# A change to a kernel

A Trainium2 kernel in raw Bass. Each change is traced through the code before it is run; then its result is given, and at the end why.

## The inputs

The reference program's inputs, by name, type and shape:

~~~text
L0_attn_x: float32 [4, 256, 256]
L0_attn_q_kernel: float32 [16, 256, 128]
L0_attn_kv_kernel: float32 [2, 8, 256, 128]
L0_attn_out_kernel: float32 [16, 128, 256]
L0_attn_q_norm_scale: float32 [128]
L0_attn_k_norm_scale: float32 [128]
L0_ffn_w_gate: float32 [256, 1024]
L0_ffn_w_up: float32 [256, 1024]
L0_ffn_w_down: float32 [1024, 256]
L1_attn_W_K: float32 [16, 128, 256]
L1_attn_W_Q: float32 [16, 128, 256]
L1_attn_W_V: float32 [16, 128, 256]
L1_attn_W_O: float32 [256, 2048]
L1_ffn_W1: float32 [1024, 256]
L1_ffn_W2: float32 [256, 1024]
L1_ffn_W3: float32 [1024, 256]
~~~

## The kernel

This version passes the check below. Parts that the changes do not touch are left out, as marked.

~~~python
from contextlib import ExitStack
import concourse.bass as bass
from concourse import mybir
F32 = mybir.dt.float32
F32R = mybir.dt.float32r
U8, U16 = mybir.dt.uint8, mybir.dt.uint16
ALU = mybir.AluOpType
ACT = mybir.ActivationFunctionType
P = 128
D = 256
NC = D // P
TOK = 1024
TILES = TOK // P
DH = 128
PAIRS = 8
UNITS = 8 * PAIRS
HID = 1024
LN_EPS = 1e-5
RMS_EPS = 1e-6
# ... lines 20 to 23 left out
WA = (1024, 1536)
WA_FFN = 2048
WB = 512
# ... lines 27 to 32 left out
SPLIT_SCORES = 8
HI_HI, HI_LO, LO_HI = (0, 0), (0, 1), (1, 0)
PASSES = (HI_HI, HI_LO, LO_HI)
def live(it, c):
    return it is not None or 0 <= c < UNITS
def need(eng, sem, it, c, per=1):
    if it is not None:
        eng.wait_ge(sem, it * (LOOP_STEP * per) + max(c, 1))
    elif c > 0:
        eng.wait_ge(sem, c)
# ... lines 43 to 47 left out
def in_parts(L, it, m):
    return it is not None or FIRST_SPLIT[L] <= m < SPLIT_VALUES
def build(nc, x_in, wa, wax, wb, wdown0, w2t, consts, scales, out):
    with ExitStack() as ctx:
        def sb(name, shape, dt=F32):
            return ctx.enter_context(nc.sbuf_tensor(name, shape, dt))
        def sem(name):
            return ctx.enter_context(nc.semaphore(name))
        bank = [ctx.enter_context(nc.psum_tensor(f"bank{i}", [P, 512], F32)) for i in range(8)]
        S_BANK, PJ_BANK, TQ_BANK, PT_BANK, O_BANK, OP_BANK = 0, 2, 4, 5, 6, 7
        x = sb("x", [P, TILES, D])
        xT = [sb("xT_hi", [P, NC, TOK], F32R), sb("xT_lo", [P, NC, TOK], F32R)]
        xn = sb("xn", [P, 4, D])
        raw_a = sb("raw_a", [P, 2, 1536])
        a_w = [[sb(f"a_{part}{s}", [P, WA_FFN], F32R) for part in ("hi", "lo")] for s in range(2)]
        b_w = [[sb(f"b_{part}{s}", [P, WB_FFN], F32R) for part in ("hi", "lo")] for s in range(2)]
        with ExitStack() as whole:
# ... lines 65 to 69 left out
            v = sb1("v", [P, 2, TILES, 2 * DH])
            qk = sb1("qk", [P, 4, TOK])
        k_gate = sb("k_gate", [P, 2, 512], F32R)
        sb("hid_last_first", [P, 1024])
        k_last = sb("k_last", [P, 2, 512], F32R)
        sb("raw_b_first0", [P, 512])
        k_raw0 = sb("k_raw0", [P, 512], F32R)
        sb("raw_b_first1", [P, 512])
# ... lines 78 to 84 stand in the diff
        def q_part(part, hh):
            return q_parts[:, 2 * hh + part, :]
# ... lines 87 to 93 stand in the diff
        probs = sb("probs", [P, 4, 384])
        probs_t = sb("probs_t", [P, 2, 384])
        negmax = sb("negmax", [P, 2, 2])
        rowsum = sb("rowsum", [P, 16, 2])
        rinv = sb("rinv", [P, 16, 2])
        sumsq = sb("sumsq", [P, 2, 3])
        meansq = sb("meansq", [P, 2, 3])
        rms_r = sb("rms_r", [P, TILES, 3])
        cst = sb("cst", [P, 1536])
        scl = sb("scl", [P, 4, DH])
        ident = cst[:, 0:128]
        mask = [cst[:, 768:1152], cst[:, 1152:1536]]
        cos_c = cst[:, 256:512].rearrange("p (i d) -> p i d", i=2)
        sin_c = cst[:, 512:768].rearrange("p (i d) -> p i d", i=2)
# ... lines 108 to 113 stand in the diff
        ln_r = sb("ln_r", [P, TILES])
        hid = qk[:, :, :].rearrange("p (b h) t -> p b (h t)", b=2).rearrange("p b (j t) -> p b j t", j=4)
        mag = v[:, 0, :, :].rearrange("p t d -> p (t d)").rearrange("p (j t) -> p j t", j=4)
        hid_late = [v[:, 1, :, :].rearrange("p t d -> p (t d)").rearrange("p (j t) -> p j t", j=4),
                    last]
        hid_last = hid_late[1]
# ... lines 120 to 129 left out
        with ExitStack() as first_layer:
# ... lines 131 to 134 left out
            cos_t = sb0("cos_t", [P, 2, 3, DH])
            sin_t = sb0("sin_t", [P, 2, 3, DH])
        v_early = sb("v_early", [P, 2, 2, 512], F32R)
        turned = [turned0, sb("turned1", [P, 2, 2, 256], F32R)]
        def v_part(L, part, slot, e):
            if L == 0:
                return b_w[slot][part][:, WB + e * DH:WB + (e + 1) * DH]
            if e < 2:
                return v_early[:, slot, part, e * D:(e + 1) * D]
            return b_w[slot][part][:, WB + (e - 2) * D:WB + (e - 1) * D]
        w2_b = work[:, 0:8 * D].rearrange("p (a d) -> p a d", d=D)
        s_x = [sem(f"x_loaded{i}") for i in range(4)]
        s_ident, s_rope, s_mask = sem("identity_loaded"), sem("rotation_loaded"), sem("masks_loaded")
        s_scl, s_w2 = sem("scales_loaded"), sem("w2_loaded")
        s_zero, s_half, s_scq = (sem(n) for n in ("zero_set", "half_set", "qscale_made"))
        s_sin, s_cos, s_second = (sem(n) for n in ("sin_made", "cos_made", "second_head_tables"))
# ... lines 151 to 157 stand in the diff
        fnames = ("whi", "w", "gate", "up", "silu", "h", "abs", "cmp", "hs", "hi", "lo", "whi2", "w2", "down", "xadd")
        ff = [{n: sem(f"F{f}_{n}") for n in fnames} for f in range(2)]
        s_late, s_late_hi, s_late_lo = (sem("late_columns_" + n) for n in ("loaded", "high", "low"))
        s_bf, s_hadmm, s_hadev = (sem(n) for n in ("butterfly", "had_product", "w2_made"))
        s_out = sem("stored")
        def ffn_pieces(f):
# ... lines 164 to 166 left out
            ps = first + late[1] if f == 0 else late[0] + late[1] + first
            if f == 1:
                ps += [(f"b{s}", s, c, c) for s in range(2) for c in (0, 512)]
            return ps
        pieces = [ffn_pieces(f) for f in range(2)]
        POOL_PIECES = 2
        def pieces_until(f, last):
            return max(i + 1 for i, p in enumerate(pieces[f]) if p[0] == last)
# ... lines 175 to 185 left out
        def ln_dve_ve(dve, st, t):
            dve.wait_ge(ln["mv"], 8 * st + t + 1)
            nc.vector.tensor_scalar(ln_ve[:, t:t + 1], ln_mv[:, t, 1:2], LN_EPS, None, ALU.add).then_inc(ln["ve"], 1)
# ... lines 189 to 192 left out
        def ln_dve_stats_two(dve, st, t):
# ... lines 194 to 197 left out
            nc.vector.tensor_scalar(ln_ve[:, t:t + 2].unsqueeze(2), ln_mv[:, t:t + 2, 1:2], LN_EPS, None,
                                    ALU.add).then_inc(ln["ve"], 2)
# ... lines 200 to 206 left out
        def ln_dve_scale(dve, st, t):
# ... lines 208 to 211 left out
            nc.vector.tensor_scalar(xn[:, t % 4, :], x[:, t, :], ln_mv[:, t, 0:1], ln_r[:, t:t + 1],
                                    ALU.subtract, ALU.mult).then_inc(ln["xn"], 1)
        def ln_pe(pe, st, t, bk):
            i = 8 * st + t
            pe.wait_ge(ln["xn"], i + 1)
            for c in range(NC):
                mm = pe.transpose(bank[bk][:, c * P:(c + 1) * P], xn[:, t % 4, c * P:(c + 1) * P], ident)
            mm.then_inc(ln["turned"], 1)
        def ln_act(act, st, t, bk):
            i = 8 * st + t
            act.wait_ge(ln["turned"], i + 1)
            src = bank[bk][:, 0:D].rearrange("p (c t) -> p c t", c=NC)
            nc.scalar.copy(xT[0][:, :, t * P:(t + 1) * P], src).then_inc(ln["hi"], 1)
        def ln_dve_lo(dve, st, t, bk):
            i = 8 * st + t
            dve.wait_ge(ln["hi"], i + 1)
            src = bank[bk][:, 0:D].rearrange("p (c t) -> p c t", c=NC)
            nc.vector.tensor_tensor(xT[1][:, :, t * P:(t + 1) * P], src, xT[0][:, :, t * P:(t + 1) * P].bitcast(F32),
                                    ALU.subtract).then_inc(ln["lo"], 1)
        def output_bank(m):
# ... lines 232 to 269 stand in the diff
            if live(it, m):
                t, slot = m % 8, (m // 8) % 2
                need(pe, s["elo"], it, m - t % 2 + 2)
                if t == 0:
                    need_pairs(pe, s["b"], it, 4 * (m // 8 + 1), 4)
                if m == SECOND_OUTPUT_FROM:
                    pe.wait_ge(s["rot" if L == 0 else "qkev"], UNITS - 1)
                    if L == 1:
                        pe.wait_ge(s["qklo"], UNITS - 1 - SPLIT_SCORES)
                    if L == 0:
                        pe.wait_ge(s["vlo"], (UNITS - FIRST_SPLIT[0]) // 2)
                elif m == SECOND_OUTPUT_TQ:
# ... lines 282 to 287 stand in the diff
                    need(pe, s["opadd"], it, m)
                for h in range(2):
                    for i, (l, r) in enumerate(PASSES):
                        mm = pe.matmul(output_bank(m)[:, h * D:(h + 1) * D], enc[l][:, h, t * P:(t + 1) * P],
                                       b_w[slot][r][:, h * D:(h + 1) * D], start=i == 0, stop=i == 2)
                mm.then_inc(s["op"], 1)
        def pe_turn_probs(pe, L, it, c):
            s = at[L]
            m = c - 2
            if live(it, m):
                need(pe, s["exp"], it, 2 * m + 2, 2)
                need(pe, s["ptev"], it, m)
                if it is not None or m > FIRST_SPLIT[L]:
                    need(pe, s["ptlo"], it, (m if it is not None else min(m, SPLIT_VALUES)) - FIRST_SPLIT[L])
                for j in range(3):
                    mm = pe.transpose(bank[PT_BANK][:, j * P:(j + 1) * P], probs[:, m % 4, j * P:(j + 1) * P], ident)
                mm.then_inc(s["pt"], 1)
        def pe_values(pe, L, it, c):
            s = at[L]
            m = c - 3
            if live(it, m):
                u = m % 8
                b, hh = u // 2, u % 2
                vc = 0 if L == 0 else hh * DH
                need(pe, s["ptev"], it, m + 1)
                need(pe, s["vev"], it, m - hh + 2)
                need(pe, s["elo"], it, m)
                if in_parts(L, it, m):
                    need(pe, s["ptlo"], it, m + 1 - FIRST_SPLIT[L])
                    need_pairs(pe, s["vlo"], it, (m - hh + 2 - FIRST_SPLIT[L]) // 2, 4)
                    for i, (l, r) in enumerate(PASSES):
                        pe.matmul(bank[O_BANK][:, 0:256], v_part(L, l, m // 8 % 2, b)[:, vc:vc + DH], turned[L][:, r, m % 2, :],
                                  start=i == 0, stop=False, skip_group_check=True)
                else:
                    pe.matmul(bank[O_BANK][:, 0:256], v_plain(L, m // 8 % 2, 2 * b)[:, vc:vc + DH], probs_t[:, m % 2, 0:256],
                              start=True, stop=False, skip_group_check=True)
                pe.matmul(bank[O_BANK][:, 128:256], v_plain(L, m // 8 % 2, 2 * b + 1)[:, vc:vc + DH], probs_t[:, m % 2, 256:384],
                          start=False, stop=True, skip_group_check=True).then_inc(s["pv"], 1)
        def pe_turn_heads(pe, L, it, c):
            s = at[L]
            if L == 0:
                m = c + 3
# ... lines 330 to 335 stand in the diff
        def pe_slot(pe, L, it, c):
            s = at[L]
            if c >= TAIL_SLOT:
                pe_turn_probs(pe, L, it, c)
                pe_output(pe, L, it, c)
# ... lines 341 to 344 left out
            if not (L == 1 and it is None and c < 2):
                pe_scores(pe, L, it, c)
            m = c + 5
            if live(it, m):
                t, slot = m % 8, (m // 8) % 2
                if t == 0:
                    if it is None and m == 0:
                        if L == 1:
                            pe.wait_ge(s["a0"], 4)
                    else:
                        need_pairs(pe, s["a"], it, 4 * (m // 8), 4)
                if it is None and m < 8 and (L == 1 or m >= 2):
                    ready = m + 1 if L == 0 else 4 * (m // 4 + 1)
                    pe.wait_ge(ln["lo"], 16 * L + ready)
                ps = bank[PJ_BANK + m % 2]
                if L == 0:
                    need(pe, s["rot"], it, m - 1)
                    if m % 2 == 0 and (it is not None or m - 2 >= FIRST_SPLIT[0]):
                        need_pairs(pe, s["vlo"], it, (m - FIRST_SPLIT[0]) // 2, 4)
                    order = [(g, p) for g in range(NC) for p in PASSES]
                    if it is None and m < 2:
                        order = [(g, p) for p in PASSES for g in range(NC)]
                    for i, (g, (l, r)) in enumerate(order):
                        if it is None and m < 2 and g == 0:
                            for part, sem in (((l, r) == HI_HI, s["a0hi"]), ((l, r) == HI_LO, s["a0"])):
                                if part:
                                    pe.wait_ge(sem, 1)
                            pe.wait_ge(ln["lo" if l else "hi"], m + 1)
                        mm = pe.matmul(ps[:, :], xT[l][:, g, t * P:(t + 1) * P], a_w[slot][r][:, g * 512:(g + 1) * 512],
                                       start=i == 0, stop=i == 5)
                else:
# ... lines 376 to 379 left out
                    for i, (g, (l, r)) in enumerate([(g, p) for g in range(NC) for p in PASSES]):
                        mm = pe.matmul(ps[:, :], a_w[slot][l][:, g * 768 + w * P:g * 768 + (w + 1) * P],
                                       xT[r][:, g, half * 512:(half + 1) * 512], start=i == 0, stop=i == 5)
                mm.then_inc(s["proj"], 1)
            pe_output(pe, L, it, c)
            if L == 1:
                m = c + 5
                if live(it, m):
                    t, slot = m % 8, (m // 8) % 2
                    if it is None and m < 8:
                        pe.wait_ge(ln["lo"], 16 + 4 * (m // 4 + 1))
                    need(pe, s["vev"], it, m)
                    need_pairs(pe, s["vlo"], it, (m + 1) // 2, 4)
                    for i, (g, (l, r)) in enumerate([(g, p) for g in range(NC) for p in PASSES]):
                        mm = pe.matmul(bank[TQ_BANK][:, 0:D], xT[l][:, g, t * P:(t + 1) * P],
                                       a_w[slot][r][:, g * 768 + 512:(g + 1) * 768], start=i == 0, stop=i == 5)
                    mm.then_inc(s["vproj"], 1)
# ... lines 397 to 401 left out
        def act_turned(act, L, it, m):
            s = at[L]
            if live(it, m):
                need(act, s["pt"], it, m + 1)
                need(act, s["pv"], it, m - 1)
                if in_parts(L, it, m):
                    nc.scalar.copy(turned[L][:, 0, m % 2, :], bank[PT_BANK][:, 0:256])
                    nc.scalar.copy(probs_t[:, m % 2, 256:384], bank[PT_BANK][:, 256:384]).then_inc(s["ptev"], 1)
                else:
                    nc.scalar.copy(probs_t[:, m % 2, :], bank[PT_BANK][:, 0:384]).then_inc(s["ptev"], 1)
        def act_slot(act, L, it, c):
# ... lines 413 to 416 left out
            if live(it, m):
                u = m % 8
                b, hh = u // 2, u % 2
                need(act, s["pv"], it, m + 1)
                need(act, s["op"], it, m - hh - 6)
                nc.scalar.copy(enc[0][:, hh, b * D:(b + 1) * D], bank[O_BANK][:, 0:D]).then_inc(s["ehi"], 1)
            m = c + 4
            if live(it, m):
                t = m % 8
                need(act, s["proj"], it, m + 1)
                if L == 0:
# ... lines 428 to 438 stand in the diff
                    if it is None and m == 0:
                        act.wait_ge(ff[0]["down"], 8)
                    src = bank[PJ_BANK + m % 2][:, :].rearrange("p (b s d) -> p s b d", b=2, s=2)
                    dst = qk1[:, :, w, half * D:(half + 1) * D].rearrange("p s (b d) -> p s b d", b=2)
                    if it is None and m < SPLIT_SCORES:
                        nc.scalar.copy(dst, src).then_inc(s["qkev"], 1)
                    else:
                        nc.scalar.copy(dst[:, 0, :, :], src[:, 0, :, :])
                        if w % 2 == 0:
                            hi = q_part(0, w // 2)[:, half * D:(half + 1) * D].rearrange("p (b d) -> p b d", b=2)
                            nc.scalar.copy(hi, src[:, 1, :, :]).then_inc(s["qkev"], 1)
                        else:
                            nc.scalar.copy(k_part(0, w // 2, half), bank[PJ_BANK + m % 2][:, :]).then_inc(s["qkev"], 1)
                    if it is None and m == 3:
# ... lines 453 to 456 left out
                    if it is None and m == 0:
                        act.wait_ge(ff[0]["cmp"], 12)
                    elif it is None and m == 8:
                        act.wait_ge(ff[0]["down"], 12)
                    src = bank[TQ_BANK][:, 0:D]
                    if t % 2 == 0 and m // 8 % 2 == 0:
                        nc.scalar.copy(v_part(1, 0, m // 8 % 2, t // 2), src).then_inc(s["vev"], 1)
                    else:
                        if t % 2 == 0:
                            nc.scalar.copy(v_part(1, 0, m // 8 % 2, t // 2), src)
                        nc.scalar.copy(v_plain(1, m // 8 % 2, t), src).then_inc(s["vev"], 1)
            if L == 0:
                m = c + 2
                if live(it, m):
# ... lines 471 to 478 stand in the diff
                act_turned(act, L, it, c - 2)
            if live(it, c):
                need(act, s["pt"], it, c - 3)
                for r, (c0, c1) in enumerate(((0, 128), (128, 384))):
                    need(act, s["max"], it, 2 * c + 1 + r, 2)
                    nc.scalar.activation(probs[:, c % 4, c0:c1], scores[:, c % 2, c0:c1], ACT.Exp,
                                         bias=negmax[:, c % 2, r:r + 1], scale=-1.0,
                                         accum_out=rowsum[:, c % 16, r:r + 1]).then_inc(s["exp"], 1)
# ... lines 487 to 492 left out
        def dve_residual(dve, L, it, c, hh):
            s, m = at[L], c - 7
            if live(it, m):
                if hh == 0:
# ... lines 497 to 500 left out
                u, r = (m - m % 2 + hh) % 16, m % 2
                nc.vector.scalar_tensor_tensor(out=x[:, m % 8, :], in0=output_bank(m)[:, hh * D:(hh + 1) * D],
                                               scalar=rinv[:, u, r:r + 1], in1=x[:, m % 8, :], op0=ALU.mult,
                                               op1=ALU.add).then_inc(s["opadd" if hh else "opadd0"], 1)
        def dve_enc_lo(dve, L, it, c):
            s, m = at[L], c - 4
            if live(it, m):
                w = m % 8
                need(dve, s["ehi"], it, m + 1)
                dst = slice((w // 2) * D, (w // 2 + 1) * D)
                nc.vector.tensor_tensor(enc[1][:, w % 2, dst], bank[O_BANK][:, 0:D], enc[0][:, w % 2, dst].bitcast(F32),
                                        ALU.subtract).then_inc(s["elo"], 1)
        def dve_turned_lo(dve, L, it, m):
            s = at[L]
            if live(it, m) and in_parts(L, it, m):
                need(dve, s["ptev"], it, m + 1)
                nc.vector.tensor_tensor(turned[L][:, 1, m % 2, :], bank[PT_BANK][:, 0:256], turned[L][:, 0, m % 2, :].bitcast(F32),
                                        ALU.subtract).then_inc(s["ptlo"], 1)
        def dve_scores_wait(dve, L, it, c):
            s = at[L]
            if live(it, c):
                need(dve, s["scores"], it, c + 1)
                need(dve, s["exp"], it, 2 * c - 2, 2)
                if L == 0:
                    need(dve, s["rp"], it, c - c % 2 + 2)
        def dve_maxima(dve, L, it, c):
            s = at[L]
            if live(it, c):
                b, hh = c % 8 // 2, c % 2
                for r, (c0, c1) in enumerate(((0, 128), (128, 384))):
                    scale = rms_r[:, 2 * b + r, hh:hh + 1] if L == 0 else -float(DH) ** -0.5
# ... lines 532 to 537 stand in the diff
                dve_residual(dve, L, it, c, 0)
                dve_rinv(dve, L, it, c)
                dve_residual(dve, L, it, c, 1)
                dve_turned_lo(dve, L, it, c - 3)
# ... lines 542 to 549 stand in the diff
                    dve_scores_wait(dve, L, it, c)
                    dve_maxima(dve, L, it, c)
                    dve_rinv(dve, L, it, c)
                return
            m = c + 4
            if live(it, m):
                t = m % 8
                if L == 1 and (it is not None or m >= SPLIT_SCORES):
                    need(dve, s["qkev"], it, m + 1)
                    half, w = t // 4, t % 4
                    if w % 2 == 0:
                        cs = slice(half * D, (half + 1) * D)
                        parts = [q_part(i, w // 2)[:, cs].rearrange("p (b d) -> p b d", b=2) for i in range(2)]
                        src = bank[PJ_BANK + m % 2][:, :].rearrange("p (b s d) -> p s b d", b=2, s=2)[:, 1, :, :]
                    else:
                        parts = [k_part(i, w // 2, half) for i in range(2)]
                        src = bank[PJ_BANK + m % 2][:, :]
                    nc.vector.tensor_tensor(parts[1], src, parts[0].bitcast(F32), ALU.subtract).then_inc(s["qklo"], 1)
                if L == 1 and t % 2 == 0:
                    need(dve, s["vev"], it, m + 1)
                    nc.vector.tensor_tensor(v_part(1, 1, m // 8 % 2, t // 2), bank[TQ_BANK][:, 0:D],
                                            v_part(1, 0, m // 8 % 2, t // 2).bitcast(F32), ALU.subtract).then_inc(s["vlo"], 1)
                if L == 0:
                    ps = bank[PJ_BANK + m % 2]
                    need(dve, s["vev"], it, m + 1)
# ... lines 575 to 584 stand in the diff
                        ps[:, 0:384].rearrange("p (a h d) -> p a h d", a=3, h=2)[:, :, ::-1, :],
                        sin_t[:, t % 2, :, :].rearrange("p a (h d) -> p a h d", h=2), ALU.mult).then_inc(s["rot"], 1)
                    if t % 2 == 0 and (it is not None or m >= FIRST_SPLIT[0]):
                        nc.vector.tensor_tensor(v_part(0, 1, m // 8 % 2, t // 2), ps[:, 384:512],
                                                v_part(0, 0, m // 8 % 2, t // 2).bitcast(F32), ALU.subtract).then_inc(s["vlo"], 1)
        def split(hi, lo, src, eng, s_hi, wait, s_lo):
            nc.gpsimd.tensor_tensor(hi, src, zero[:, 0:1].broadcast_to(list(src.shape)), ALU.add).then_inc(s_hi, 1)
            wait()
            nc.gpsimd.tensor_tensor(lo, src, hi.bitcast(F32), ALU.subtract).then_inc(s_lo, 1)
        def pool_slot(pool, L, it, c):
            s = at[L]
            if L == 0:
# ... lines 597 to 602 stand in the diff
                    need(pool, s["rot"], it, m + 1)
                    nc.gpsimd.tensor_tensor(rot_a[:, m % 2, :], rot_a[:, m % 2, :], rot_b[:, m % 2, :],
                                            ALU.add).then_inc(s["radd"], 1)
                    need(pool, s["radd"], it, m + 1)
                    need(pool, s["rp"], it, m + 1)
                    nc.gpsimd.tensor_tensor(rot_a[:, m % 2, 256:384], rot_a[:, m % 2, 256:384],
                                            rms_r[:, t, 2:3].broadcast_to([P, DH]), ALU.mult).then_inc(s["roped"], 1)
            m = c + 5
            second = L == 1 and it is None and -2 <= c < 2
            if second or (it is not None or 8 <= m < 64) and m % 2 == 0:
                pair, part = (1, c + 2) if second else (m // 8 + 1, m % 8 // 2)
                w, slot = WA[L] // 4, pair % 2
                if part == 0:
                    need_pairs(pool, raw_as[L][slot], it, 16 * (pair // 2 + 1), 8)
# ... lines 617 to 619 left out
                    if L == 1 and it is None and pair == 1:
                        pool.wait_ge(ff[0]["up"], 16)
                cs = slice(part * w, (part + 1) * w)
                done = 4 * (pair - 1) + part + 1
                split(a_w[slot][0][:, cs], a_w[slot][1][:, cs], raw_a[:, slot, cs], pool, s["ahi"],
                      lambda: need_pairs(pool, s["ahi"], it, done, 4), s["a"])
            m = c - 6
            if (it is not None or -8 <= m < 56) and m % 2 == 0:
                pair, part = m // 8 + 1, m % 8 // 2
                w, slot = WB // 4, pair % 2
                if part == 0:
                    need_pairs(pool, raw_bs[L][slot], it, 16 * (pair // 2 + 1), 8)
# ... lines 632 to 646 left out
        def pe_gate_up(pe, f, k, tiles=range(4)):
# ... lines 648 to 650 left out
            for j in tiles:
                i = 4 * k + j
                r = i % 3
                if j == 0:
                    pe.wait_ge(ln["lo"], base + 4 * (th + 1))
# ... lines 656 to 677 left out
                else:
                    pe.wait_ge(L["ptev"], UNITS)
                    pe.wait_ge(ln["lo"], base + 4)
                    if f == 0:
                        pe.wait_ge(L["opadd"], UNITS - 1)
                for up in range(2):
                    ps = bank[2 * r + up]
                    for q, (g, (l, rr)) in enumerate([(g, p) for g in range(NC) for p in PASSES]):
                        c0 = g * HID + up * 512 + j * P
                        mm = pe.matmul(ps[:, :], a_w[t][l][:, c0:c0 + P], xT[rr][:, g, th * 512:(th + 1) * 512],
                                       start=q == 0, stop=q == 5)
                    mm.then_inc(s["up" if up else "gate"], 1)
                turns = (((), (4,), (5,), (6,), (7,)) if f == 0 else ((4,), (5, 6), (7,), ()))
                if i < len(turns):
                    for tile in turns[i]:
# ... lines 693 to 696 left out
                        else:
                            pe.wait_ge(ln["lo"], base + tile - 1)
                        ln_pe(pe, 2 * f + 1, tile, 6 + tile % 2)
        def pe_gate_up_part(pe, half):
            s, cs = ff[0], slice(half * D, (half + 1) * D)
            pe.wait_ge(ln["lo"], 8 + 2 * (half + 1))
            for up in range(2):
                for q, (g, (l, rr)) in enumerate([(g, p) for g in range(NC) for p in PASSES]):
                    c0 = g * HID + up * 512
                    mm = pe.matmul(bank[up][:, cs], a_w[0][l][:, c0:c0 + P], xT[rr][:, g, cs], start=q == 0, stop=q == 5)
                if half == 1:
                    mm.then_inc(s["up" if up else "gate"], 1)
        def pe_drain0(pe):
            L = at[0]
            for t in range(4):
# ... lines 712 to 720 left out
                elif t >= 2:
                    pe.wait_ge(ln["lo"], 8 + t - 1)
# ... lines 723 to 731 left out
        def pe_down(pe, f, k, tiles=range(4)):
            s, L = ff[f], at[f]
            t = k % 2
            for tt in tiles:
                d = 4 * k + tt
                if tt == 0:
# ... lines 738 to 741 left out
                    else:
                        pe.wait_ge(s["hi"], 4 * k + 4)
                        pe.wait_ge(s["lo"], 4 * k + 4)
                        if k < 2:
                            need_pieces(pe, f, f"b{t}")
                if d < 2:
                    pe.wait_ge(ln["lo"], 16 * f + 16)
                if d >= 2:
                    pe.wait_ge(s["xadd"], d - 1)
                if f == 0:
                    for j in range(4):
                        mm = pe.matmul(bank[6 + d % 2][:, 0:D], hidden(0, k, j)[:, tt * P:(tt + 1) * P],
                                       raw_b[:, t, j * D:(j + 1) * D], start=j == 0, stop=j == 3)
                else:
                    for q, (j, (l, r)) in enumerate([(j, p) for j in range(4) for p in PASSES]):
                        mm = pe.matmul(bank[6 + d % 2][:, 0:D], encf[l][:, j, tt * P:(tt + 1) * P],
                                       b_w[t][r][:, j * D:(j + 1) * D], start=q == 0, stop=q == 11)
                mm.then_inc(s["down"], 1)
        def down_bank(f, d):
            return (bank[6], bank[7], *((bank[0], bank[1]) if f == 0 else (bank[2], bank[3])))[d % (2 if d < 12 else 4)]
        def pe_last_down0(pe, tt):
# ... lines 763 to 765 left out
            for j in range(4):
                if tt == 0:
                    pe.wait_ge(ff[0]["hs"], 12 + j + 1)
                mm = pe.matmul(down_bank(0, 12 + tt)[:, 0:D], hidden(0, 3, j)[:, tt * P:(tt + 1) * P],
                               raw_b[:, 1, j * D:(j + 1) * D], start=j == 0, stop=j == 3)
            mm.then_inc(ff[0]["down"], 1)
        def pe_last_down1(pe):
# ... lines 773 to 775 left out
            for j in range(4):
                pe.wait_ge(s["hi"], 12 + j + 1)
                pe.wait_ge(s["lo"], 12 + j + 1)
                for tt in range(4):
                    for q, (l, r) in enumerate(PASSES):
                        mm = pe.matmul(down_bank(1, 12 + tt)[:, 0:D], encf[l][:, j, tt * P:(tt + 1) * P],
                                       b_w[1][r][:, j * D:(j + 1) * D],
                                       start=j == 0 and q == 0, stop=j == 3 and q == 2)
                    if j == 3:
                        mm.then_inc(s["down"], 1)
# ... lines 786 to 849 left out
        def act_hi(act, k, tiles=range(4)):
# ... lines 851 to 854 left out
            for j in tiles:
                act.wait_ge(ff[1]["h"], 4 * k + j + 1)
                nc.scalar.copy(encf[0][:, j, :], hid[:, k % 2, j, :]).then_inc(ff[1]["hi"], 1)
        def act_hadamard(act, q):
            act.wait_ge(s_hadmm, q + 1)
            nc.scalar.mul(w2_a[:, 2 * q:2 * q + 2, :].rearrange("p a d -> p (a d)"), bank[S_BANK + q % 2][:, :],
                          float(HID) ** -0.5).then_inc(s_hadev, 1)
# ... lines 862 to 901 left out
        def dve_hidden(dve, f, i):
# ... lines 903 to 906 left out
            if i == 0:
                dve.wait_ge(at[f]["scores"], UNITS)
            if i == 8 and f == 0:
                dve.wait_ge(at[0]["pv"], UNITS)
            if k >= 2 and f == 1:
                dve.wait_ge(s["hi"], 4 * k - 8 + j + 1)
                dve.wait_ge(s["lo"], 4 * k - 8 + j + 1)
            nc.vector.tensor_tensor(hidden(f, k, j), bank[2 * (i % 3) + 1][:, :], gate[:, i % 2, :],
                                    ALU.mult).then_inc(s["h"], 1)
# ... lines 916 to 926 left out
        def dve_drain0(dve):
# ... lines 928 to 930 left out
            def lo(t):
# ... lines 932 to 972 left out
        def dve_xadd(dve, f, k, tt):
# ... lines 974 to 976 left out
            nc.vector.tensor_tensor(x[:, t, :], down_bank(f, d)[:, 0:D], x[:, t, :], ALU.add).then_inc(s["xadd"], 1)
# ... lines 978 to 989 left out
        def dve_count(dve, k, step):
            if step == 0:
                dve.wait_ge(ff[0]["cmp"], 3 * k + 3)
                nc.vector.tensor_scalar(flags2[:, 6:8, :], flags2[:, 4:6, :], -1.0, 257.0, ALU.mult, ALU.add).then_inc(s_sum, 1)
                nc.vector.tensor_tensor(sums2[:, 0:2, :], flags2[:, 0:2, :], flags2[:, 2:4, :], ALU.add).then_inc(s_sum, 1)
                nc.vector.tensor_tensor(sums2[:, 2:4, :], flags2[:, 0:4:2, :], flags2[:, 1:4:2, :], ALU.add).then_inc(s_sum, 1)
            else:
                dve.wait_ge(s_sum, 3 * k + 3)
                nc.vector.tensor_tensor(votes2[:, 0:2, :], sums2[:, 0:2, :], flags2[:, 4:8:2, :], ALU.add).then_inc(s_vote, 1)
                nc.vector.tensor_tensor(votes2[:, 2:4, :], sums2[:, 2:4, :], flags2[:, 7:3:-2, :], ALU.add).then_inc(s_vote, 1)
        def dve_keep(dve, k, half):
# ... lines 1001 to 1003 left out
            nc.vector.scalar_tensor_tensor(out=h, in0=votes[:, j:j + 2, :], scalar=1.5, in1=h, op0=(ALU.is_ge, ALU.is_lt)[half],
                                           op1=ALU.mult).then_inc(ff[0]["hs"], 2)
        def act_piece(act, n):
            hi, _, source = piece_views(act, 0, n)
            nc.scalar.copy(hi, source).then_inc(ff[0]["whi2"], 1)
        def dve_piece(dve, n):
            hi, lo, source = piece_views(dve, 0, n)
            dve.wait_ge(ff[0]["whi2"], n - POOL_PIECES + 1)
            nc.vector.tensor_tensor(lo, source, hi.bitcast(F32), ALU.subtract).then_inc(ff[0]["w2"], 1)
        A0 = WA[1] // 4
        def act_next_a(act):
            act.wait_ge(raw_as[1][0], 16)
            act.wait_ge(ff[0]["up"], 12)
            for part in range(4):
                cs = slice(part * A0, (part + 1) * A0)
                nc.scalar.copy(a_w[0][0][:, cs], raw_a[:, 0, cs]).then_inc(at[1]["a0hi"], 1)
        def dve_next_a(dve, *parts):
            for part in parts:
                cs = slice(part * A0, (part + 1) * A0)
                dve.wait_ge(at[1]["a0hi"], part + 1)
                nc.vector.tensor_tensor(a_w[0][1][:, cs], raw_a[:, 0, cs], a_w[0][0][:, cs].bitcast(F32),
                                        ALU.subtract).then_inc(at[1]["a0"], 1)
# ... lines 1026 to 1064 left out
        def dve_ffn1_lo(dve, k, tiles=range(4)):
            s = ff[1]
            for j in tiles:
                dve.wait_ge(s["hi"], 4 * k + j + 1)
                nc.vector.tensor_tensor(encf[1][:, j, :], hid[:, k % 2, j, :], encf[0][:, j, :].bitcast(F32),
                                        ALU.subtract).then_inc(s["lo"], 1)
# ... lines 1071 to 1087 left out
        def piece_views(eng, f, n):
            what, slot, col, src = pieces[f][n]
# ... lines 1090 to 1101 left out
            else:
                eng.wait_ge(L["op"], UNITS - 8 * (1 - slot))
# ... lines 1104 to 1108 left out
        def pool_piece(pool, f, n):
            hi, lo, source = piece_views(pool, f, n)
            split(hi, lo, source, pool, ff[f]["whi"], lambda: pool.wait_ge(ff[f]["whi"], n + 1), ff[f]["w"])
        def pool_piece_lo(pool, f, n):
            hi, lo, source = piece_views(pool, f, n)
            pool.wait_ge(ff[f]["whi"], n + 1)
            nc.gpsimd.tensor_tensor(lo, source, hi.bitcast(F32), ALU.subtract).then_inc(ff[f]["w"], 1)
        def late_tile(part, j):
            return part.rearrange("p (u c) -> p u c", u=2)[:, :, j * P:(j + 1) * P]
        def act_late_hi(act, j):
            act.wait_ge(s_late, 32)
            src = late_tile(hid_last[:, 0:2, :].rearrange("p j t -> p (j t)"), j)
            nc.scalar.copy(late_tile(a_w[0][0][:, HID:2 * HID], j), src).then_inc(s_late_hi, 1)
        def pool_late_lo(pool, j):
            pool.wait_ge(s_late_hi, j + 1)
            src = late_tile(hid_last[:, 0:2, :].rearrange("p j t -> p (j t)"), j)
            hi = late_tile(a_w[0][0][:, HID:2 * HID], j).bitcast(F32)
            nc.gpsimd.tensor_tensor(late_tile(a_w[0][1][:, HID:2 * HID], j), src, hi, ALU.subtract).then_inc(s_late_lo, 1)
        def act_piece_hi(act, f, n):
            hi, _, source = piece_views(act, f, n)
            nc.scalar.copy(hi, source).then_inc(ff[f]["whi"], 1)
# ... lines 1130 to 1148 left out
        def pool_head(c):
# ... lines 1150 to 1155 left out
            if 5 <= c <= 10:
                n = c - 5
                src, dst = ((w2_a, w2_b), (w2_b, w2_a))[n // 2 % 2]
# ... lines 1159 to 1163 left out
                nc.gpsimd.tensor_tensor(b[:, :, n % 2, :], a[:, :, 0, :], a[:, :, 1, :],
                                        (ALU.add, ALU.subtract)[n % 2]).then_inc(s_bf, 1)
# ... lines 1166 to 1169 left out
        def _(sp):
# ... lines 1171 to 1173 left out
            for L in range(2):
                s = at[L]
                def load_a(it, pair):
                    slot = pair % 2
# ... lines 1178 to 1180 left out
                    if it is None and pair == 2:
                        sp.wait_ge(s["a0"], 1 if L == 0 else 4)
# ... lines 1183 to 1185 left out
                    if not (L == 0 and it is None and pair == 0):
                        sp.dma_start(raw_a[:, slot, 0:WA[L]], wa[L][n]).then_inc(raw_as[L][slot], 16)
                def load_b(it, pair):
                    slot = pair % 2
# ... lines 1190 to 1192 left out
                    if it is not None or pair < PAIRS:
                        need_pairs(sp, s["b"], it, 4 * (pair - 1), 4)
                        sp.dma_start(raw_b[:, slot, 0:WB], wb[L][n]).then_inc(raw_bs[L][slot], 16)
# ... lines 1196 to 1231 left out
            sp.dma_start(o_v[:, 0:4, :], x[:, 0:4, :]).then_inc(s_out, 16)
            for t in range(4, 8):
                sp.wait_ge(ff[1]["xadd"], 8 + t + 1)
                sp.dma_start(o_v[:, t, :], x[:, t, :]).then_inc(s_out, 16)
            sp.wait_ge(s_out, 5 * 16)
        @block.gpsimd
# ... lines 1238 to 1245 stand in the diff
            for a in (0, 2):
                nc.gpsimd.tensor_tensor(cos_t[:, :, a, :], cos_c, scl[:, a // 2, :].unsqueeze(1).broadcast_to([P, 2, DH]),
                                        ALU.mult).then_inc(s_cos, 1)
                if a == 0:
                    ln_pool_two(pool, 0, 2)
            slots(pool, 0, pool_slot, pool_head0, pool_tail(pool, 0))
# ... lines 1252 to 1257 left out
            for n in range(5, len(pieces[1])):
                if pieces[1][n][0] == "b1" and pieces[1][n - 1][0] == "b0":
                    pool.wait_ge(ff[1]["lo"], 4)
# ... lines 1261 to 1263 left out
        def _(act):
# ... lines 1265 to 1270 left out
            nc.scalar.copy(a_w[0][0][:, 0:WA[0]], raw_a[:, 0, 0:WA[0]]).then_inc(at[0]["a0hi"], 1)
# ... lines 1272 to 1274 left out
            nc.scalar.copy(sin_t[:, :, 1, :], sin_t[:, :, 0, :]).then_inc(s_second, 1)
            act.wait_ge(s_cos, 1)
            nc.scalar.copy(cos_t[:, :, 1, :], cos_t[:, :, 0, :]).then_inc(s_second, 1)
            for L in range(2):
                def head(c):
# ... lines 1280 to 1284 left out
                    if L == 0 and -3 <= c < 1:
# ... lines 1286 to 1288 left out
                        nc.scalar.copy(a_w[1][0][:, cs], raw_a[:, 1, cs]).then_inc(at[0]["ahi"], 1)
# ... lines 1290 to 1308 left out
        def _(dve):
# ... lines 1310 to 1313 left out
            dve.wait_ge(at[0]["a0hi"], 1)
            nc.vector.tensor_tensor(a_w[0][1][:, 0:WA[0]], raw_a[:, 0, 0:WA[0]], a_w[0][0][:, 0:WA[0]].bitcast(F32),
                                    ALU.subtract).then_inc(at[0]["a0"], 1)
# ... lines 1317 to 1319 left out
            nc.vector.tensor_scalar(scl[:, 0::2, :], scl[:, 0::2, :], -ATTN_SCALE, None, ALU.mult).then_inc(s_scq, 1)
# ... lines 1321 to 1324 left out
            for a in (0, 2):
                nc.vector.tensor_tensor(sin_t[:, :, a, :], sin_c, scl[:, 2 + a // 2, :].unsqueeze(1).broadcast_to([P, 2, DH]),
                                        ALU.mult).then_inc(s_sin, 1)
# ... lines 1328 to 1332 left out
            for L in range(2):
# ... lines 1334 to 1350 left out
                def head(c):
# ... lines 1352 to 1371 left out
                    if L == 0 and -3 <= c < 1:
                        cs = slice((c + 3) * QA, (c + 4) * QA)
                        dve.wait_ge(at[0]["ahi"], c + 4)
                        nc.vector.tensor_tensor(a_w[1][1][:, cs], raw_a[:, 1, cs], a_w[1][0][:, cs].bitcast(F32),
                                                ALU.subtract).then_inc(at[0]["a"], 1)
# ... lines 1377 to 1396 left out
        def _(pe):
# ... lines 1398 to 1400 left out
            for L in range(2):
                def head(c):
# ... lines 1403 to 1405 left out
                    elif L == 0 and -3 <= c < 1:
                        pe.wait_ge(ln["lo"], c + 6)
# ... lines 1408 to 1416 left out
                    elif L == 1 and c == -2:
                        pe.wait_ge(ln["lo"], 20)
                        ln_pe(pe, 2, 6, LN2_BANK[6])
                        pe_scores(pe, 1, None, 0)
                        pe.wait_ge(ln["lo"], 21)
# ... lines 1422 to 1424 left out
                def tail(t):
                    if L == 1 and 1 <= t < 5:
                        pe_hadamard(pe, t - 1)
                    if 1 <= t < 5:
                        if t == 1:
                            pe.wait_ge(at[L]["rot" if L == 0 else "qkev"], UNITS)
                            if L == 1:
                                pe.wait_ge(at[L]["qklo"], UNITS - SPLIT_SCORES)
                            pe.wait_ge(at[L]["opadd"], SECOND_OUTPUT_TQ - 1)
                        elif t >= 3:
                            pe.wait_ge(ln["lo"], 8 * (2 * L + 1) + t - 2)
# ... lines 1436 to 1459 left out
def kernel(**inputs):
# ... lines 1461 to 1482 left out
    sq, sk = a["L0_attn_q_norm_scale"], a["L0_attn_k_norm_scale"]
# ... lines 1484 to 1497 left out
~~~

## The check

Each version is built for the chip and then run in the instruction-level simulator with its race detector on. The run must end, and the outputs must be finite and agree with the reference within bounds. A version can fail by a data race, a semaphore race, a deadlock, NaN or inf, wrong values, a read of memory that it has not written, or a refusal by the build. The simulator fills memory that was never written with NaN and refuses most reads of bytes that still belong to an earlier tile.

## Change 1, to the kernel above

~~~diff
--- before.py
+++ after.py
@@ -78,7 +78,7 @@
         k_raw1 = sb("k_raw1", [P, 512], F32R)
         sb("v_first", [P, 1024])
         k_v = sb("k_v", [P, 2, 512], F32R)
-        sb("v_second", [P, 2048])
+        k0_parts = sb("k0_parts", [P, 2, TOK], F32R)
         sb("qk_first", [P, 2048])
         q_parts = sb("q_parts", [P, 4, 512], F32R)
         qk1 = qk[:, :, :].rearrange("p a t -> p (a t)").rearrange("p (s w x) -> p s w x", s=2, w=4)
@@ -87,7 +87,10 @@
         def k_part(part, hh, half):
             return ((k_gate[:, 0, :], k_gate[:, 1, :]), (k_last[:, 0, :], k_last[:, 1, :]),
                     (k_raw0[:, :], k_raw1[:, :]), (k_v[:, 0, :], k_v[:, 1, :]))[2 * hh + part][half]
+        v0 = v[:, 0, :, :].rearrange("p t d -> p (t d)").rearrange("p (s t d) -> p s t d", s=2, t=TILES)
         def v_plain(L, slot, t):
+            if L == 0:
+                return v0[:, slot, t, :]
             return v[:, slot, t // 2 if L == 1 and slot == 0 else t, :]
         enc = [sb("enc_hi", [P, 2, TOK], F32R), sb("enc_lo", [P, 2, TOK], F32R)]
         scores = sb("scores", [P, 2, 384])
@@ -108,6 +111,7 @@
         had = cst[:, 128:256]
         zero = sb("zero", [P, 1])
         neg_half = sb("neg_half", [P, TILES])
+        rms_eps = sb("rms_eps", [P, 3])
         ln_stats = sb("ln_stats", [P, 4, 6])
         ln_mv = sb("ln_mv", [P, TILES, 2])
         ln_ve = sb("ln_ve", [P, TILES])
@@ -151,7 +155,7 @@
         ln = {n: sem("ln_" + n) for n in ("stats", "mv", "ve", "r", "xn", "turned", "hi", "lo")}
         names = ("scores", "max", "exp", "rinv", "pt", "ptev", "pv", "ehi", "elo", "op", "opadd0", "opadd",
                  "proj", "vproj", "qkev", "vev", "sq", "ms", "rp", "rot", "radd", "roped", "tq", "tqev",
-                 "a0hi", "a0", "ahi", "a", "bhi", "b", "ptlo", "vlo", "qklo")
+                 "a0hi", "a0", "ahi", "a", "bhi", "b", "ptlo", "vlo", "qklo", "tqlo")
         at = [{n: sem(f"L{L}_{n}") for n in names} for L in range(2)]
         raw_as = [[sem(f"L{L}_raw_a{s}") for s in range(2)] for L in range(2)]
         raw_bs = [[sem(f"L{L}_raw_b{s}") for s in range(2)] for L in range(2)]
@@ -232,38 +236,35 @@
             if m < SECOND_OUTPUT_FROM or m % 2:
                 return bank[OP_BANK]
             return bank[TQ_BANK if m >= SECOND_OUTPUT_TQ else PJ_BANK]
-        def pe_scores1(pe, it, c, b, hh):
-            s, ps = at[1], bank[S_BANK + c % 2]
-            q, k, ts = 2 * hh, 2 * hh + 1, slice(b * P, (b + 1) * P)
-            pe.matmul(ps[:, 0:128], qk1[:, 0, q, ts], qk1[:, 0, k, ts], start=True, stop=True)
-            if it is not None or c >= SPLIT_SCORES:
-                k0 = b % 2 * D
-                for i, (l, r) in enumerate(PASSES):
-                    mm = pe.matmul(ps[:, 128:384], q_part(l, hh)[:, ts], k_part(r, hh, b // 2)[:, k0:k0 + D],
-                                   start=i == 0, stop=i == 2)
-            else:
-                mm = pe.matmul(ps[:, 128:384], qk1[:, 1, q, ts], qk1[:, :, k, ts], start=True, stop=True)
-            mm.then_inc(s["scores"], 1)
         def pe_scores(pe, L, it, c):
             s = at[L]
             if live(it, c):
                 u = c % 8
                 b, hh = u // 2, u % 2
                 need(pe, s["max"], it, 2 * c - 2, 2)
+                lo = it is not None or c >= SPLIT_SCORES
                 if L == 0:
                     need(pe, s["tqev"], it, c - hh + 2)
+                    if lo:
+                        need(pe, s["tqlo"], it, c - hh + 2 - SPLIT_SCORES)
                     q, k = hh, 2
                 else:
                     need(pe, s["qkev"], it, c - u + 4 * (b // 2) + 2 * hh + 2)
-                    if it is not None or c >= SPLIT_SCORES:
+                    if lo:
                         need(pe, s["qklo"], it, c - u + 4 * (b // 2) + 2 * hh + 2 - SPLIT_SCORES)
-                    pe_scores1(pe, it, c, b, hh)
-                    return
-                ps = bank[S_BANK + c % 2]
-                t0 = b * D
-                pe.matmul(ps[:, 0:128], qk[:, q, t0:t0 + 128], qk[:, k, t0:t0 + 128], start=True, stop=True)
-                pe.matmul(ps[:, 128:384], qk[:, q, t0 + 128:t0 + 256], qk[:, k, t0:t0 + 256],
-                          start=True, stop=True).then_inc(s["scores"], 1)
+                    q, k = 2 * hh, 2 * hh + 1
+                ps, ts = bank[S_BANK + c % 2], slice(b * P, (b + 1) * P)
+                pe.matmul(ps[:, 0:128], qk1[:, 0, q, ts], qk1[:, 0, k, ts], start=True, stop=True)
+                if lo:
+                    for i, (l, r) in enumerate(PASSES):
+                        if L == 0:
+                            lhs, rhs = q_parts[:, 2 * l + hh, ts], k0_parts[:, r, b * D:(b + 1) * D]
+                        else:
+                            lhs, rhs = q_part(l, hh)[:, ts], k_part(r, hh, b // 2)[:, b % 2 * D:(b % 2 + 1) * D]
+                        mm = pe.matmul(ps[:, 128:384], lhs, rhs, start=i == 0, stop=i == 2)
+                else:
+                    mm = pe.matmul(ps[:, 128:384], qk1[:, 1, q, ts], qk1[:, :, k, ts], start=True, stop=True)
+                mm.then_inc(s["scores"], 1)
         def pe_output(pe, L, it, c):
             s = at[L]
             m = c - 6
@@ -282,6 +283,8 @@
                     pe.wait_ge(s["tqev" if L == 0 else "vev"], UNITS)
                     if L == 1:
                         pe.wait_ge(s["vlo"], UNITS // 2)
+                    else:
+                        pe.wait_ge(s["tqlo"], UNITS - SPLIT_SCORES)
                 elif m > SECOND_OUTPUT_FROM:
                     pe.wait_ge(s["opadd"], m - 1)
                 else:
@@ -330,6 +333,8 @@
                 if live(it, m):
                     need(pe, s["roped"], it, m + 1)
                     need(pe, s["tqev"], it, m)
+                    if it is not None or m > SPLIT_SCORES:
+                        need(pe, s["tqlo"], it, m - SPLIT_SCORES)
                     for j in range(3):
                         mm = pe.transpose(bank[TQ_BANK][:, j * P:(j + 1) * P], rot_a[:, m % 2, j * P:(j + 1) * P], ident)
                     mm.then_inc(s["tq"], 1)
@@ -428,11 +433,11 @@
                     need(act, s["ms"], it, m - 1)
                     for a in range(3):
                         nc.scalar.activation(gate[:, m % 2, a * DH:(a + 1) * DH], bank[PJ_BANK + m % 2][:, a * DH:(a + 1) * DH], ACT.Square,
-                                             accum_out=sumsq[:, m % 2, a:a + 1]).then_inc(s["sq"], 1)
+                                             scale=float(DH) ** -0.5, accum_out=sumsq[:, m % 2, a:a + 1]).then_inc(s["sq"], 1)
                     need(act, s["pv"], it, m - t % 2 - 14)
                     if t % 2 == 0 and (it is not None or m >= FIRST_SPLIT[0]):
                         nc.scalar.copy(v_part(0, 0, m // 8 % 2, t // 2), bank[PJ_BANK + m % 2][:, 384:512])
-                    nc.scalar.copy(v[:, m // 8 % 2, t, 0:DH], bank[PJ_BANK + m % 2][:, 384:512]).then_inc(s["vev"], 1)
+                    nc.scalar.copy(v0[:, m // 8 % 2, t, :], bank[PJ_BANK + m % 2][:, 384:512]).then_inc(s["vev"], 1)
                 else:
                     half, w = t // 4, t % 4
                     need(act, s["scores"], it, m - t + 4 * half - 4)
@@ -471,8 +476,16 @@
                     t = m % 8
                     need(act, s["tq"], it, m + 1)
                     need(act, s["scores"], it, m - t % 2 - 6)
-                    nc.scalar.copy(qk[:, 0:3, t * P:(t + 1) * P],
-                                   bank[TQ_BANK][:, 0:384].rearrange("p (a t) -> p a t", a=3)).then_inc(s["tqev"], 1)
+                    src = bank[TQ_BANK][:, 0:384].rearrange("p (a t) -> p a t", a=3)
+                    ts, odd = slice(t // 2 * P, (t // 2 + 1) * P), t % 2
+                    if it is None and m < SPLIT_SCORES:
+                        nc.scalar.copy(qk1[:, odd, 0:3, ts], src).then_inc(s["tqev"], 1)
+                    else:
+                        nc.scalar.copy(k0_parts[:, 0, t * P:(t + 1) * P], src[:, 2, :])
+                        if odd:
+                            nc.scalar.copy(q_parts[:, 0:2, ts], src[:, 0:2, :]).then_inc(s["tqev"], 1)
+                        else:
+                            nc.scalar.copy(qk1[:, 0, 0:3, ts], src).then_inc(s["tqev"], 1)
             if L == 0 and it is None and UNITS - 2 <= c < UNITS:
                 act_late_hi(act, c - UNITS + 2)
             if c >= TAIL_SLOT:
@@ -532,6 +545,17 @@
                     nc.vector.tensor_tensor_reduce(out=scores[:, c % 2, c0:c1], in0=bank[S_BANK + c % 2][:, c0:c1],
                                                    in1=mask[L][:, c0:c1], scale=scale, scalar=HIGH, op0=ALU.add, op1=ALU.min,
                                                    accum_out=negmax[:, c % 2, r:r + 1]).then_inc(s["max"], 1)
+        def dve_heads_lo(dve, L, it, c):
+            s, m = at[L], c + 2
+            if L == 0 and (it is not None or SPLIT_SCORES <= m < UNITS):
+                t = m % 8
+                ts = slice(t // 2 * P, (t // 2 + 1) * P)
+                need(dve, s["tqev"], it, m + 1)
+                if t % 2:
+                    nc.vector.tensor_tensor(q_parts[:, 2:4, ts], bank[TQ_BANK][:, 0:D].rearrange("p (a t) -> p a t", a=2),
+                                            q_parts[:, 0:2, ts].bitcast(F32), ALU.subtract)
+                nc.vector.tensor_tensor(k0_parts[:, 1, t * P:(t + 1) * P], bank[TQ_BANK][:, 256:384],
+                                        k0_parts[:, 0, t * P:(t + 1) * P].bitcast(F32), ALU.subtract).then_inc(s["tqlo"], 1)
         def dve_slot(dve, L, it, c):
             s = at[L]
             if c < TAIL_SLOT:
@@ -542,8 +566,10 @@
                 dve_scores_wait(dve, L, it, c)
                 dve_enc_lo(dve, L, it, c)
                 dve_maxima(dve, L, it, c)
+                dve_heads_lo(dve, L, it, c)
             else:
                 if c < UNITS:
+                    dve_heads_lo(dve, L, it, c)
                     dve_residual(dve, L, it, c, 0)
                     dve_enc_lo(dve, L, it, c)
                     dve_residual(dve, L, it, c, 1)
@@ -575,10 +601,6 @@
                     need(dve, s["tq"], it, m - 1)
                     nc.vector.tensor_tensor(rot_a[:, m % 2, :], ps[:, 0:384],
                                             cos_t[:, t % 2, :, :].rearrange("p a d -> p (a d)"), ALU.mult)
-                    need(dve, s["sq"], it, 3 * m + 3, 3)
-                    need(dve, s["rp"], it, m - 1)
-                    nc.vector.tensor_scalar(meansq[:, m % 2, :], sumsq[:, m % 2, :], 1.0 / DH, RMS_EPS,
-                                            ALU.mult, ALU.add).then_inc(s["ms"], 1)
                     need(dve, s["radd"], it, m - 1)
                     nc.vector.tensor_tensor(
                         rot_b[:, m % 2, :].rearrange("p (a h d) -> p a h d", a=3, h=2),
@@ -597,6 +619,8 @@
                 m = c + 3
                 if live(it, m):
                     t = m % 8
+                    need(pool, s["sq"], it, 3 * m + 3, 3)
+                    nc.gpsimd.tensor_tensor(meansq[:, m % 2, :], sumsq[:, m % 2, :], rms_eps[:, :], ALU.add).then_inc(s["ms"], 1)
                     need(pool, s["ms"], it, m + 1)
                     need(pool, s["max"], it, 2 * (m - t % 2) - 12, 2)
                     nc.gpsimd.tensor_tensor(rms_r[:, t, :], meansq[:, m % 2, :], neg_half[:, 0:3], ALU.pow).then_inc(s["rp"], 1)
@@ -1238,8 +1262,9 @@
         def _(pool):
             nc.gpsimd.memset(zero[:, :], 0.0).then_inc(s_zero, 1)
             nc.gpsimd.memset(neg_half[:, :], -0.5).then_inc(s_half, 1)
+            nc.gpsimd.memset(rms_eps[:, :], RMS_EPS).then_inc(s_half, 1)
             pool.wait_ge(s_zero, 1)
-            pool.wait_ge(s_half, 1)
+            pool.wait_ge(s_half, 2)
             ln_pool_two(pool, 0, 0)
             pool.wait_ge(s_rope, 16)
             pool.wait_ge(s_scq, 1)
~~~

### Trace

1. Hunks in order.
 - `k0_parts` [P,2,1024] F32R replaces the spacer `v_second` (2048 words).
 - `v0` views `v[:, 0]` as 2 slots x 8 tiles x 128, and `v_plain(0, ...)` uses it.
 - New `rms_eps` [P,3], and a new semaphore `tqlo` per layer.
 - `pe_scores` absorbs `pe_scores1`. Layer 0 takes three passes from unit 8 on.
 - `pe_output` and `pe_turn_heads` gain `tqlo` waits for TQ_BANK (bank 4).
 - ACT: Square gains a scale, V goes to `v0`, and transposed heads go to `qk1`, `q_parts` and `k0_parts`.
 - DVE: new `dve_heads_lo`, called in both slot branches. The `meansq` block goes, with its waits on `sq` and `rp`.
 - Pool: makes `meansq` and memsets `rms_eps`; the `s_half` wait becomes 2.

2. Overlay sizes. `v` is 2*8*256 = 4096 words. The pieces over it are `v_first` 1024, `k_v` 1024 and `k0_parts` 2048, so `k0_parts` is exactly `v[:, 1]`. `v0` needs 2*8*128 = 2048 words, exactly `v[:, 0]`. The two are disjoint. `q_parts` covers words 2048 to 4095 of `qk`, which is `qk1[:, 1]`. SBUF grows by 12 bytes before padding; the full total cannot be formed. The printed semaphores come to about 136, and the Trainium skill's overview gives 256.

3. V reuse. Tile m writes `v0[:, m // 8 % 2, t, :]` after `need(act, s["pv"], it, m - t % 2 - 14)`. Tile 16 needs pv 2, so units 0 and 1, the readers of the old tiles 0 and 1, are done. Tile 17 also needs 2. `pe_values` has `vc = 0` for layer 0, and the [P,128] operand fits. Closed.

4. First pair of heads. Tiles 0 to 7 write `qk1[:, odd, 0:3, ts]`. Unit 0 reads `qk1[:, 0, 0, 0:128]` against `qk1[:, 0, 2, 0:128]`, then `qk1[:, 1, 0, 0:128]` against `qk1[:, :, 2, 0:128]`, even tile then odd. That is the old key order. The wait is tqev 2, covering both tiles. Closed.

5. Handover at m = 8 and 9. ACT waits scores 8-0-6 = 2 and writes `k0_parts[:, 0, 0:128]` and `qk1[:, 0, 0:3, 0:128]`. At m = 9 it waits scores 2 again, writes `k0_parts[:, 0, 128:256]`, then `q_parts[:, 0:2, 0:128]`. Does the low write `q_parts[:, 2:4, 0:128]` destroy the old odd key in `qk1[:, 1, 2, 0:128]`? Its readers are units 0 and 1, and DVE waits tqev 10, issued after ACT's scores wait. Ordered.

6. Inside the loop, m = 25 (t = 1, ts 0:128). ACT waits scores 25-1-6 = 18, so units 16 and 17, which read tiles 16 and 17, are complete. The low halves inherit this through `need(dve, s["tqev"], it, m + 1)`. For the last tile, m = 63, the wait is 56, covering units 54 and 55. Closed.

7. Does tqev cover the first ACT copy, which has no increment? The Trainium skill's PSUM page says ScalarE queues are strict FIFO and engine-attached updates fire on completion. The increment sits on the later ACT copy in the same stream, so DVE's reads of `k0_parts` hi and `q_parts` hi follow both, and ACT's bank 4 reads are over before DVE's begin. At odd t the first DVE subtraction likewise precedes the one that carries `tqlo`.

8. `tqlo` counts. Tile m makes it m-7. Unit 8 waits 8-0+2-8 = 2, tiles 8 and 9. Unit 9 waits 9-1-6 = 2. Unit 63 waits 63-1+2-8 = 56, all tiles. The transpose of tile 9 waits 1, tile 8's low read; tile 63 waits 55. For m = 8 the guard `m > SPLIT_SCORES` skips, and there is no low read earlier. In the loop `need` adds it * LOOP_STEP, matching one increment per unit. The loop's base c is left out; the layer-1 code with the same `it is not None` split condition already requires scores at c >= 8 there. Output on bank 4 waits `UNITS - SPLIT_SCORES` = 56. Every PE write of bank 4 in these printed lines follows the DVE read.

9. Operands. In the scores, `q_parts[:, 2 * l + hh, ts]` is written as hi rows 0:2 and lo rows 2:4, agreeing with index 2*l + hh. `k0_parts[:, r, b * D:(b + 1) * D]` is tiles 2b and 2b+1, 256 columns, into `ps[:, 128:384]`. Both sides are F32R and written as F32R. The even-tile product stays plain F32 from `qk1[:, 0]`. The first-pass start clears bits of the bank, not data, so the finished columns 0:128 survive, as the Trainium skill's PSUM page has it. DVE's low op has one PSUM input and one SBUF input. Legal.

10. Deadlock. In DVE slot c, heads_lo (tile c+2) comes after `dve_maxima(c)`, which needs scores c+1. PE scores(c) needs at most tile c+1, made in DVE slot c-1. The transpose of tile c+3 in PE slot c needs tile c+2's low part, hence scores(c) issued first. Is `pe_turn_heads` after `pe_scores` in the slot? Its call is among lines left out (341 to 344 or 397 to 401), so the order cannot be read. If it came first, PE would stop at c = 6: tile 9 needs tqlo 1, from DVE slot 6 after maxima(6), which needs scores(6). This is a residual risk, not a finding.

11. Rest of that ring with heads after scores: tile c+2 reaches ACT slot c from PE slot c-1, which needs roped c+3 (Pool slot c-1), which needs rot c+3 (DVE slot c-2). All go backwards. In the tail, `dve_heads_lo` is first in the slot: c = 61 handles m = 63, before residual 54; PE turned tile 63 at slot 60 and needed only tile 62. c = 62 gives m = 64 and is excluded by `< UNITS`. No cycle there.

12. `meansq` on Pool. It waits sq 3m+3, then reads three sums. Overwriting `meansq[:, m % 2]` needs pow of m-2 done: the earlier `need(pool, s["rp"], it, m + 1)` for tile m-2 demands exactly rp m-1. ACT's overwrite of `sumsq` waits ms m-1, so Pool's read of m-2 is over. Pow waits ms m+1. `rms_eps` is filled under s_half 2 before use. Neither operand is PSUM.

13. Values. Square(x * 128^-0.5) sums to the mean square, and Pool adds 1e-6. That is the old 1.0/DH times the sum plus RMS_EPS.

14. Removed DVE waits. Did `sq` protect bank PJ? DVE still waits vev m+1, whose ACT copy follows the Squares in the FIFO. Did `rp` protect others? `rot_a` has tq m-1, `rot_b` has radd m-1, and `rms_r` in the maxima has its own rp wait. Closed.

15. Layer end. `hid` over `qk` starts after scores UNITS, and DVE's low writes precede those scores. `hid_late[0]` over `k0_parts` waits pv UNITS at i == 8 and is later than scores UNITS. `mag` over `v[:, 0]` now meets the last pair's V in words 1024 to 2047, formerly in `v[:, 1]`. Tiles j = 2 and 3 of `mag` come from i = 2 onward. Its printed else branch waits opadd 63; output 62 needed elo 64, hence pv 64. Whether i = 2 takes that branch is left out, but it is the only one naming ptev UNITS, the condition for bank 5, which is i = 2's bank. Tiles j = 0 and 1 lie in slot 0, pair 6, as before.

16. Weighing. No printed line yields a fault. The riskiest new access is the DVE low read of bank 4 against the next transpose, closed by `need(pe, s["tqlo"], it, m - SPLIT_SCORES)`. Among the unseen places are the call order in `pe_slot` and the `mag` guard; a failure would most likely be a hang or a race there. The forecast is a pass.

Verdict before the run: it passes the check (chance of passing: 82 in 100).

### Result

The version passed the check. It also gave the right result on a Trainium2 chip.

## Why change 1 passed

A near version deadlocked:

~~~text
DeadlockException: Deadlock detected!
simulate(): machine quiescent with 13 timeline(s) still parked — deadlock:
  The program has branches, so an instruction said to be still to come may never run.
  Core 0: PE is stuck at I-6210 (Matmult, kernel.py:339): L0_tqlo (Sem156) is 54 and must be >= 55. Everything found on this core that adds to it has run; DVE I-3616 (TensorTensor, kernel.py:575) is the last in program order.
  Core 0: ACT is stuck at I-1828 (EventSemaphore, just before kernel.py:484): L0_tq (Sem145) is 63 and must be >= 64. PE I-6212 (Matmult, kernel.py:339) would add 1, but comes 2 instructions after I-6210, where PE is stuck.
[cut]
~~~

From that version to this one:

~~~diff
--- before.py
+++ after.py
@@ -546,4 +546,15 @@
                                                    in1=mask[L][:, c0:c1], scale=scale, scalar=HIGH, op0=ALU.add, op1=ALU.min,
                                                    accum_out=negmax[:, c % 2, r:r + 1]).then_inc(s["max"], 1)
+        def dve_heads_lo(dve, L, it, c):
+            s, m = at[L], c + 2
+            if L == 0 and (it is not None or SPLIT_SCORES <= m < UNITS):
+                t = m % 8
+                ts = slice(t // 2 * P, (t // 2 + 1) * P)
+                need(dve, s["tqev"], it, m + 1)
+                if t % 2:
+                    nc.vector.tensor_tensor(q_parts[:, 2:4, ts], bank[TQ_BANK][:, 0:D].rearrange("p (a t) -> p a t", a=2),
+                                            q_parts[:, 0:2, ts].bitcast(F32), ALU.subtract)
+                nc.vector.tensor_tensor(k0_parts[:, 1, t * P:(t + 1) * P], bank[TQ_BANK][:, 256:384],
+                                        k0_parts[:, 0, t * P:(t + 1) * P].bitcast(F32), ALU.subtract).then_inc(s["tqlo"], 1)
         def dve_slot(dve, L, it, c):
             s = at[L]
@@ -556,6 +567,8 @@
                 dve_enc_lo(dve, L, it, c)
                 dve_maxima(dve, L, it, c)
+                dve_heads_lo(dve, L, it, c)
             else:
                 if c < UNITS:
+                    dve_heads_lo(dve, L, it, c)
                     dve_residual(dve, L, it, c, 0)
                     dve_enc_lo(dve, L, it, c)
@@ -565,14 +578,4 @@
                     dve_rinv(dve, L, it, c)
                 return
-            m = c + 2
-            if L == 0 and (it is not None or SPLIT_SCORES <= m < UNITS):
-                t = m % 8
-                ts = slice(t // 2 * P, (t // 2 + 1) * P)
-                need(dve, s["tqev"], it, m + 1)
-                if t % 2:
-                    nc.vector.tensor_tensor(q_parts[:, 2:4, ts], bank[TQ_BANK][:, 0:D].rearrange("p (a t) -> p a t", a=2),
-                                            q_parts[:, 0:2, ts].bitcast(F32), ALU.subtract)
-                nc.vector.tensor_tensor(k0_parts[:, 1, t * P:(t + 1) * P], bank[TQ_BANK][:, 256:384],
-                                        k0_parts[:, 0, t * P:(t + 1) * P].bitcast(F32), ALU.subtract).then_inc(s["tqlo"], 1)
             m = c + 4
             if live(it, m):
~~~

The easiest place to break was the end of layer 0. PE turns tile 63 into bank 4 only after `need(pe, s["tqlo"], it, m - SPLIT_SCORES)`, which is 63 - 8 = 55, the low part of tile 62. Tile m raises `tqlo` to m - 7, and DVE makes tile c + 2, so tile 62 belongs to DVE slot 60.

The near version kept the low-part block after the `return` of the branch for `c >= TAIL_SLOT`. Its message shows `L0_tqlo` at 54 with 55 needed. The count 54 is tile 61, from slot 59, and every DVE instruction found that adds to it had run. Slots 60 and 61 therefore returned before the block. ACT then waits for `L0_tq` 64, the turn of tile 63, which stands behind the stuck PE instruction.

This version calls `dve_heads_lo` in both branches. In the tail it stands first under `if c < UNITS:`, so slots 60 and 61 bring the count to 55 and 56, which also serves unit 63's wait of 56.

The deciding rule comes from code and message: every count waited for needs an increment issued on the path where it falls due, the early return included.

The trace in hindsight. The forecast was right. Step 11 decided it: it places tile 63's low part in tail slot 61, and says the turn of tile 63 "needed only tile 62". It does not name DVE slot 60, where tile 62's low part is made; step 8 has the matching counts, 55 and 56. 

Step 10's doubt about the call order of `pe_turn_heads` rested on left-out lines. The pass rules out the hang at c = 6 that it described. Step 15 rested on unseen branches of `pe_gate_up` for the `mag` overlay; the simulator reported no race there, and the chip gave the right result. Step 8 left the loop's base open; no deadlock came of it.

To carry over. When a per-slot step gains a semaphore that another engine waits on, check that the slot function issues it in every branch where an increment is still due, tail slots behind an early return included, and match the last increment to the last wait.
